# A change to a kernel

A Trainium2 kernel in Tile. Each change is traced through the code before it is run; then its result is given, and at the end why.

## The inputs

From the reference program:

~~~python
kernel_name = 'mk_seq_postln_d1_jaxref_r4_fa05a4'
~~~

The reference program's inputs, by name, type and shape:

~~~text
L0_attn_x: float32 [8, 1024, 256]
L0_attn_Wq: float32 [256, 256]
L0_attn_bq: float32 [256]
L0_attn_Wk: float32 [256, 256]
L0_attn_bk: float32 [256]
L0_attn_Wv: float32 [256, 256]
L0_attn_bv: float32 [256]
L0_attn_Wo: float32 [256, 256]
L0_attn_bo: float32 [256]
L0_ffn_router_w0: float32 [256, 32]
L0_ffn_wg0: float32 [32, 256, 128]
L0_ffn_wu0: float32 [32, 256, 128]
L0_ffn_wd0: float32 [32, 128, 256]
L0_ffn_router_w1: float32 [256, 32]
L0_ffn_wg1: float32 [32, 256, 128]
L0_ffn_wu1: float32 [32, 256, 128]
L0_ffn_wd1: float32 [32, 128, 256]
~~~

## The kernel

This version passes the check below. Parts that the changes do not touch are left out, as marked.

~~~python
from collections import defaultdict
from contextlib import ExitStack, nullcontext
import numpy as np
import concourse.bass as bass
import concourse.tile as tile
from concourse import mybir
from concourse.bass import ds, ts
from concourse.masks import make_identity
from concourse._compat import with_exitstack
F32 = mybir.dt.float32
BF16 = mybir.dt.bfloat16
I32 = mybir.dt.int32
U32 = mybir.dt.uint32
AF = mybir.ActivationFunctionType
ALU = mybir.AluOpType
AX = mybir.AxisListType
P = 128
B, L, D = 8, 1024, 256
H, DH = 16, 16
E, HID, TOPK = 32, 128, 2
NG = H // 4
NTB = L // P
NT = B * NTB
NU = B * NG
CAP = B * L
BLK = 256
NBLK = B * L * TOPK // BLK + E
EPS = 1e-5
SPU = 2 * NTB
SPB = NG * SPU
LEAD = 8
KQ = 96
QPARTS = (0, 1, 2, 0, 1, 0)
KPARTS = (0, 0, 0, 1, 1, 2)
def bc(ap, axis, n):
    ap = ap.unsqueeze(axis)
    shape = list(ap.shape)
    shape[axis] = n
    return ap.to_broadcast(shape)
@with_exitstack
def postln_attn_moe_kernel(ctx: ExitStack, tc: tile.TileContext, x, Wq, bq, Wk, bk, Wv, bv, Wo, bo,
                           rw0, wg0, wu0, wd0, rw1, wg1, wu1, wd1, rope, out):
    nc = tc.nc
    PSUM = bass.MemoryType.PSUM
    const = ctx.enter_context(tc.tile_pool(name="const", bufs=1))
    dram = ctx.enter_context(tc.tile_pool(name="dram", bufs=1, space=bass.MemoryType.DRAM))
    xs = [dram.tile([E * CAP, D], F32, name=f"xs{g}") for g in range(2)]
    ys = [dram.tile([NBLK * BLK, D], F32, name=f"ys{g}") for g in range(2)]
    yd = dram.tile([B * L, D], F32, name="yd")
# ... lines 50 to 56 stand in the diff
        return tc.keep_in_program_order(nc.sync.dma_start(dst, src))
    ident = const.tile([P, P], F32, name="ident")
    make_identity(nc, ident)
    identb = const.tile([P, P], BF16, name="identb")
    nc.vector.tensor_copy(identb, ident)
    ones = const.tile([P, P], F32, name="ones")
    nc.vector.memset(ones, 1.0)
    before = const.tile([P, P], F32, name="before")
    nc.gpsimd.memset(before, 1.0)
    nc.gpsimd.affine_select(out=before, in_=before, compare_op=ALU.is_gt, fill=0.0, base=0,
                            pattern=[[1, P]], channel_multiplier=-1)
    epsc = const.tile([P, 1], F32, name="epsc")
    nc.vector.memset(epsc, EPS)
    iota_e = const.tile([P, E], F32, name="iota_e")
    nc.gpsimd.iota(iota_e, pattern=[[1, E]], base=0, channel_multiplier=0,
                   allow_small_or_imprecise_dtypes=True)
    iota_r = const.tile([P, E], F32, name="iota_r")
    nc.gpsimd.iota(iota_r, pattern=[[BLK, E]], base=0, channel_multiplier=0,
                   allow_small_or_imprecise_dtypes=True)
    iota_p = const.tile([P, 1], F32, name="iota_p")
    nc.gpsimd.iota(iota_p, pattern=[[1, 1]], base=0, channel_multiplier=1,
                   allow_small_or_imprecise_dtypes=True)
    idx_all = const.tile([P, 2, B, 2 * NTB], F32, name="idx_all")
    rank_all = const.tile([P, 2, B, 2 * NTB], F32, name="rank_all")
    wt_all = const.tile([P, 2, B, 2 * NTB], F32, name="wt_all")
    pos_all = const.tile([P, 2, B, 2 * NTB], I32, name="pos_all")
    count = const.tile([P, 2 * E], F32, name="count")
    nc.vector.memset(count, 0.0)
    attn = ExitStack()
    wpool = attn.enter_context(tc.tile_pool(name="wpool", bufs=1))
    cs = wpool.tile([P, 2, L], F32, name="cs")
    wqT = wpool.tile([P, 2, 2, P], F32, name="wqT")
    wkT = wpool.tile([P, 2, 2, P], F32, name="wkT")
    wvT = wpool.tile([P, 2, D], F32, name="wvT")
    woT = wpool.tile([P, 2, D], F32, name="woT")
    wr = wpool.tile([P, 2, 2 * E], F32, name="wr")
    bqc = wpool.tile([P, 2], F32, name="bqc")
    bkc = wpool.tile([P, 2], F32, name="bkc")
    bob = wpool.tile([P, D], F32, name="bob")
    vt = [wpool.tile([P, NTB, H, DH + 1], F32, name=f"vt{i}") for i in range(2)]
    qs = [wpool.tile([KQ + 3, 4, L], BF16, name=f"qs{i}") for i in range(3)]
    ks = [wpool.tile([KQ + 3, 4, L], BF16, name=f"ks{i}") for i in range(3)]
# ... lines 99 to 105 stand in the diff
        return w8.tile([P, 2, L], F32, tag="w8", name=name)
    xin = {}
# ... lines 108 to 132 stand in the diff
                    nc.tensor.transpose(ps[:, ic, ts(oc, P)], wn[name][:, oc, ts(ic, P)], ident)
            for ic in range(2):
                if name in "qk":
                    for a in range(2):
                        nc.vector.tensor_copy(
                            dst[:, ic, a, :].rearrange("p (h i) -> p h i", h=H),
                            ps[:, ic, 0:D].rearrange("p (h a i) -> p h a i", a=2, i=DH // 2)[:, :, a, :])
                else:
                    nc.vector.tensor_copy(dst[:, ic, :], ps[:, ic, 0:D])
        bvr = wl.tile([P, 2, P], F32, name="bvr")
        for c in range(2):
            nc.vector.tensor_scalar_mul(bvr[:, c, :], ones, bvc[:, c : c + 1])
        ps = ps2("psbo")
        for c in range(2):
            nc.tensor.matmul(ps[:, 0, 0:D], bvr[:, c, :], woT[:, c, :], start=(c == 0), stop=(c == 1))
        nc.vector.tensor_tensor(bob, bo1, ps[:, 0, 0:D], ALU.add)
    for i in range(3):
        nc.gpsimd.memset(ks[i][KQ : KQ + 3, :, :], 1.0)
    for v in vt:
        nc.gpsimd.memset(v[:, :, :, DH:], 1.0)
    zero = wpool.tile([P, D], F32, name="zero")
    nc.gpsimd.memset(zero, 0.0)
# ... lines 155 to 160 stand in the diff
            xT[b] = wide(f"xT{b}")
        ps = ps2(f"psx{b}_{half}")
        for t in range(4):
            for ic in range(2):
                nc.tensor.transpose(ps[:, ic, ts(t, P)], xin[b][:, half * 4 + t, ts(ic, P)], ident)
        nc.scalar.copy(xT[b][:, :, ts(half, 512)], ps)
    def project_qk(b, op, half):
        if half == 0:
            raw[b, op] = wide(f"raw{b}_{op}")
        ps = ps2(f"psqk{b}_{op}_{half}")
        w, bias = ((wqT, bqc), (wkT, bkc))[op]
        for a in range(2):
            for ic in range(2):
                nc.tensor.matmul(ps[:, a, :], w[:, ic, a, :], xT[b][:, ic, ts(half, 512)],
                                 start=(ic == 0), stop=(ic == 1))
        for a in range(2):
            nc.scalar.activation(raw[b, op][:, a, ts(half, 512)], ps[:, a, :], AF.Identity,
                                 bias=bias[:, a : a + 1])
    def rotate(b, op, eng):
        r = raw.pop((b, op))
        t = wide(f"rt{b}_{op}")
        cos, sin = cs[:, 0, :], cs[:, 1, :]
        for a in range(2):
            eng.tensor_tensor(t[:, a, :], r[:, a, :], sin, ALU.mult)
        for a in range(2):
# ... lines 186 to 207 stand in the diff
        for t in range(4):
            for ic in range(2):
                nc.tensor.matmul(v4[:, t, :], xT[b][:, ic, ts(half * 4 + t, P)], wvT[:, ic, :],
                                 start=(ic == 0), stop=(ic == 1))
        nc.scalar.copy(vt[b % 2][:, ts(half, 4), :, 0:DH], v4.rearrange("p t (h i) -> p t h i", h=H))
    negm = {}
    def max_tile(m):
        u, k = divmod(m, 4 * NTB)
        t, j = divmod(k, 4)
        if k == 0:
            negm[u] = a2.tile([P, NTB, 4], F32, tag="negm", name=f"negm{u}")
        ps = ps2(f"psm{u}_{k}")
        for half in range(2):
            nc.tensor.matmul(ps[:, half, :], qs[u % 3][0:KQ, j, ts(t, P)],
                             ks[u % 3][0:KQ, j, ts(half, 512)], start=True, stop=True)
        nc.vector.tensor_reduce(negm[u][:, t, j : j + 1], ps.rearrange("p a n -> p (a n)"), AX.X,
                                ALU.max, negate=True)
    negp = {}
    def max_split(u):
        n = negm.pop(u)
        negp[u] = pt = a2.tile([P, NTB, 3, 4], BF16, tag="negp", name=f"negp{u}")
        nc.vector.tensor_copy(pt[:, :, 0, :], n)
        nc.vector.tensor_tensor(n, n, pt[:, :, 0, :], ALU.subtract)
        nc.vector.tensor_copy(pt[:, :, 1, :], n)
        nc.vector.tensor_tensor(pt[:, :, 2, :], n, pt[:, :, 1, :], ALU.subtract)
    def max_turn(u):
        pt = negp.pop(u)
        ps = p2.tile([P, L], BF16, tag="p2", name=f"psn{u}")
        for t in range(NTB):
            nc.tensor.transpose(ps[0:12, ts(t, P)], pt[:, t].rearrange("p s j -> p (s j)"), identb)
        nm = a2.tile([12, L], BF16, tag="nm", name=f"nm{u}")
        nc.scalar.copy(nm, ps[0:12, :])
        load(qs[u % 3][KQ : KQ + 3, :, :], nm)
    es = {}
    def score(u, s, j):
        half, c = divmod(s, NTB)
        if j == 0:
            es[u, s] = a3.tile([P, 4, 512], F32, tag="es", name=f"es{u}_{s}")
        ps = p1.tile([P, 512], F32, tag="p1", name=f"pss{u}_{s}_{j}")
        nc.tensor.matmul(ps, ks[u % 3][:, j, ts(c, P)], qs[u % 3][:, j, ts(half, 512)],
                         start=True, stop=True)
        nc.scalar.activation(es[u, s][:, j, :], ps, AF.Exp, scale=DH ** -0.5)
    def values(u, s):
        half, c = divmod(s, NTB)
        b, g = divmod(u, NG)
        e = es.pop((u, s))
        for j in range(4):
            nc.tensor.matmul(av[ds(32 * j, DH + 1), :], vt[b % 2][:, c, 4 * g + j, :], e[:, j, :],
                             start=(c == 0), stop=(c == NTB - 1))
        if c == NTB - 1:
            ev = a2.tile([P, 512], F32, tag="ev", name=f"ev{u}_{half}")
            nc.scalar.copy(ev, av)
            load(avd[b % 2][ts(g, 4), :, ts(half, 512)], ev)
    def layernorm_stats(pool, rows, n, name):
        st = pool.tile([P, n, 6], F32, tag="bst", name=f"bst{name}")
        mv = pool.tile([P, n, 2], F32, tag="mv", name=f"mv{name}")
        for i in range(n):
            nc.vector.bn_stats(st[:, i, :], rows[:, i, :])
            nc.vector.bn_aggr(mv[:, i, :], st[:, i, :])
# ... lines 267 to 301 stand in the diff
                                     start=(c == 0), stop=(c == 1))
# ... lines 303 to 397 stand in the diff
                    s = 2 * t + k
                    sca = nc.gpsimd.indirect_dma_start(
                        out=xs[g][:, :],
                        out_offset=bass.IndirectOffsetOnAxis(ap=self.spos[:, g, s : s + 1], axis=0),
                        in_=self.rows[:, t, :], in_offset=None)
# ... lines 403 to 430 stand in the diff
    for b in range(1, B):
        s0 = SPB * (b - 1) - 8
        at(s0 - 4, lambda b=b: load_x(b))
        for half in range(2):
            at(s0 + half, lambda b=b, h=half: make_xT(b, h))
            for op in range(2):
                at(s0 + 2 + 4 * op + 2 * half, lambda b=b, o=op, h=half: project_qk(b, o, h))
# ... lines 438 to 471 stand in the diff
        more = m < 4 * NTB * NU
        u, s = divmod(step, SPU)
        live = 0 <= step < NS
        if live:
            score(u, s, 0)
            score(u, s, 1)
        if more:
            max_tile(m)
        if live:
            score(u, s, 2)
            score(u, s, 3)
        if more:
            max_tile(m + 1)
        if step >= 1:
            values(*divmod(step - 1, SPU))
        run(step)
    for step in sorted(todo):
        run(step)
    attn.close()
    dp = ctx.enter_context(tc.tile_pool(name="dp", bufs=1))
    d2 = ctx.enter_context(tc.tile_pool(name="d2", bufs=2))
    nb = dp.tile([P, 2 * E], F32, name="nb")
    big = dp.tile([P, 2 * E, E], F32, name="big")
    nc.vector.tensor_tensor(big, bc(count, 2, E), bc(iota_r, 1, 2 * E), ALU.is_gt)
    nc.vector.tensor_reduce(nb, big, AX.X, ALU.add)
    ends = nb.rearrange("p (g e) -> p g e", g=2)
    step = 1
    while step < E:
        nxt = dp.tile([P, 2, E], F32, name=f"ends{step}")
        nc.vector.tensor_copy(nxt[:, :, 0:step], ends[:, :, 0:step])
        nc.vector.tensor_tensor(nxt[:, :, step:], ends[:, :, step:], ends[:, :, 0 : E - step], ALU.add)
        ends, step = nxt, 2 * step
    first = dp.tile([P, 2, E], F32, name="first")
    nc.vector.tensor_tensor(first, ends, nb.rearrange("p (g e) -> p g e", g=2), ALU.subtract)
    nc.vector.tensor_scalar_mul(first, first, float(BLK))
    cnt = count.rearrange("p (g e) -> p g e", g=2)
    nbv = nb.rearrange("p (g e) -> p g e", g=2)
    lim = dp.tile([P, 2, E], F32, name="lim")
    nc.vector.tensor_scalar(lim, cnt, float(-BLK), 0.0, op0=ALU.add, op1=ALU.max)
    thr = dp.tile([P, 2, E], F32, name="thr")
    nc.vector.tensor_scalar(thr, nbv, -1.0, float(BLK), op0=ALU.add, op1=ALU.mult)
    sh = dp.tile([P, 2, E], F32, name="sh")
    nc.vector.tensor_tensor(sh, thr, lim, ALU.subtract)
    blk = dp.tile([P, 2, 2], I32, name="blk")
    for g in range(2):
        o = dp.tile([P, E], F32, tag="bo", name=f"bo{g}")
        o2 = dp.tile([P, E], F32, tag="bo2", name=f"bo2{g}")
        v = dp.tile([P, 4], F32, tag="bv", name=f"bv{g}")
        nc.vector.tensor_scalar(o, ends[:, g, :], iota_p, None, op0=ALU.is_le)
        nc.vector.tensor_reduce(v[:, 0:1], o, AX.X, ALU.add)
        nc.vector.tensor_scalar_min(v[:, 0:1], v[:, 0:1], float(E - 1))
        nc.vector.tensor_scalar(o, iota_e, v[:, 0:1], None, op0=ALU.is_equal)
        nc.vector.tensor_tensor(o2, o, first[:, g, :], ALU.mult)
        nc.vector.tensor_reduce(v[:, 1:2], o2, AX.X, ALU.add)
        nc.vector.tensor_tensor(o2, o, lim[:, g, :], ALU.mult)
        nc.vector.tensor_reduce(v[:, 2:3], o2, AX.X, ALU.add)
        nc.vector.scalar_tensor_tensor(v[:, 1:2], iota_p, float(BLK), v[:, 1:2], op0=ALU.mult,
                                       op1=ALU.subtract)
        nc.vector.tensor_tensor(v[:, 1:2], v[:, 1:2], v[:, 2:3], ALU.min)
        nc.vector.scalar_tensor_tensor(v[:, 3:4], v[:, 0:1], float(CAP), v[:, 1:2], op0=ALU.mult,
                                       op1=ALU.add)
        nc.vector.tensor_copy(blk[:, g, 0:1], v[:, 0:1])
        nc.vector.tensor_copy(blk[:, g, 1:2], v[:, 3:4])
    yres = dp.tile([P, NT, D], F32, name="yres")
    for b in range(B):
        nc.scalar.dma_start(yres[:, ts(b, NTB), :], ydv[:, ts(b, NTB), :])
    for g in range(2):
        for b in range(0, B, 2):
            ix = idx_all[:, g, b : b + 2, :].rearrange("p b s -> p (b s)")
            rk = rank_all[:, g, b : b + 2, :].rearrange("p b s -> p (b s)")
            n = 4 * NTB
            oh = d2.tile([P, n, E], F32, tag="oh2", name=f"oh2{g}_{b}")
            nc.vector.tensor_tensor(oh, bc(ix, 2, E), bc(iota_e, 1, n), ALU.is_equal)
            look = []
            for i, tab in enumerate((first, thr, sh)):
                pr = d2.tile([P, n, E], F32, tag="pr", name=f"pr{g}_{b}_{i}")
                nc.gpsimd.tensor_tensor(pr, oh, bc(tab[:, g, :], 1, n), ALU.mult)
                sl = d2.tile([P, n], F32, tag=f"sl{i}", name=f"sl{g}_{b}_{i}")
                nc.vector.tensor_reduce(sl, pr, AX.X, ALU.add)
                look.append(sl)
            f, t, h = look
            nc.vector.tensor_tensor(t, rk, t, ALU.is_ge)
            nc.vector.tensor_tensor(h, h, t, ALU.mult)
            nc.vector.tensor_tensor(f, f, h, ALU.add)
            nc.vector.tensor_tensor(pos_all[:, g, b : b + 2, :].rearrange("p b s -> p (b s)"), f, rk,
                                    ALU.add)
    def slot(g, i, k):
        b, t = divmod(i, NTB)
        return bass.IndirectOffsetOnAxis(ap=pos_all[:, g, b, 2 * t + k : 2 * t + k + 1], axis=0)
    w3 = ctx.enter_context(tc.tile_pool(name="w3", bufs=4))
    m3 = ctx.enter_context(tc.tile_pool(name="m3", bufs=3))
    g6 = ctx.enter_context(tc.tile_pool(name="g6", bufs=8))
    px = ctx.enter_context(tc.tile_pool(name="px", bufs=2, space=PSUM))
    pg = ctx.enter_context(tc.tile_pool(name="pg", bufs=3, space=PSUM))
    py = ctx.enter_context(tc.tile_pool(name="py", bufs=2, space=PSUM))
    weights = ((wg0, wu0, wd0), (wg1, wu1, wd1))
    xload = []
    def block(g, n):
        nm = f"{g}_{n}"
        with tc.issue_after(xload[-4]) if len(xload) >= 4 else nullcontext():
            e = nc.sync.value_load(blk[n : n + 1, g, 0:1], min_val=0, max_val=E - 1)
            r0 = nc.sync.value_load(blk[n : n + 1, g, 1:2], min_val=0, max_val=E * CAP - BLK)
        wgu = w3.tile([P, 2, 2, HID], F32, tag="wgu", name=f"wgu{nm}")
        wdt = w3.tile([P, D], F32, tag="wd", name=f"wd{nm}")
        for i in range(2):
            nc.sync.dma_start(wgu[:, i, :, :].rearrange("p j f -> p (j f)"),
                              weights[g][i][ds(e, 1)].rearrange("e (p j) f -> p (e j f)", j=2))
        nc.sync.dma_start(wdt, weights[g][2][ds(e, 1)].rearrange("e p f -> p (e f)"))
        xb = m3.tile([P, 2, D], F32, tag="xb", name=f"xb{nm}")
        ld = nc.sync.dma_start(xb, xs[g][ds(r0, BLK), :].rearrange("(s p) d -> p s d", p=P))
        xload.append(ld.ins)
        ps = px.tile([P, 2, BLK], F32, tag="px", name=f"px{nm}")
        for j in range(2):
            for s in range(2):
                nc.tensor.transpose(ps[:, j, ts(s, P)], xb[:, s, j:D:2], ident)
        xbT = m3.tile([P, 2, BLK], F32, tag="xbT", name=f"xbT{nm}")
        nc.vector.tensor_copy(xbT, ps)
        pgu = pg.tile([P, 2, BLK], F32, tag="pgu", name=f"pgu{nm}")
# ... lines 590 to 592 left out
        hT = m3.tile([P, BLK], F32, tag="hT", name=f"hT{nm}")
        nc.scalar.activation(hT, pgu[:, 0, :], AF.Silu)
        nc.vector.tensor_tensor(hT, hT, pgu[:, 1, :], ALU.mult)
        pyt = py.tile([P, 2, D], F32, tag="py", name=f"py{nm}")
        for s in range(2):
            nc.tensor.matmul(pyt[:, s, :], hT[:, ts(s, P)], wdt, start=True, stop=True)
        yb = m3.tile([P, 2, D], F32, tag="yb", name=f"yb{nm}")
        nc.scalar.copy(yb, pyt)
        nc.scalar.dma_start(ys[g][ts(n, BLK), :].rearrange("(s p) d -> p s d", p=P), yb)
    def combine(g, i):
        b, t = divmod(i, NTB)
        for k in range(2):
            y = g6.tile([P, D], F32, tag="y", name=f"y{g}_{i}_{k}")
            nc.gpsimd.indirect_dma_start(out=y, out_offset=None, in_=ys[g][:, :], in_offset=slot(g, i, k))
            nc.vector.scalar_tensor_tensor(yres[:, i, :], y, wt_all[:, g, b, 2 * t + k : 2 * t + k + 1],
                                           yres[:, i, :], op0=ALU.mult, op1=ALU.add)
# ... lines 609 to 617 left out
    for i in range(0, NT, 4):
        for j in range(i, i + 4):
            combine(1, j)
        rows = yres[:, i : i + 4, :]
        mv = layernorm_stats(m3, rows, 4, f"f{i}")
        o = m3.tile([P, 4, D], F32, tag="o", name=f"o{i}")
        for j in range(4):
            nc.vector.tensor_scalar(o[:, j, :], rows[:, j, :], mv[:, j, 0:1], mv[:, j, 1:2],
                                    op0=ALU.subtract, op1=ALU.mult)
        nc.sync.dma_start(ov[:, i : i + 4, :], o)
def rope_table():
    inv = np.float32(1.0) / np.float32(10000.0) ** (np.arange(0, DH, 2, dtype=np.float32) / np.float32(DH))
    freqs = np.outer(inv, np.arange(L, dtype=np.float32))
    rows = np.stack([np.cos(freqs), np.sin(freqs)], axis=1).astype(np.float32)
    return np.ascontiguousarray(np.tile(rows, (H, 1, 1)))
# ... lines 633 to 635 left out
def kernel(**inputs):
# ... lines 637 to 643 left out
    args.append(nc.dram_tensor("out_0_dram", (B, L, D), F32, kind="ExternalOutput").ap())
# ... lines 645 to 648 left out
~~~

## The check

Each version is built for the chip and then run in the instruction-level simulator with its race detector on. The run must end, and the outputs must be finite and agree with the reference within bounds. A version can fail by a data race, a semaphore race, a deadlock, NaN or inf, wrong values, a read of memory that it has not written, or a refusal by the build. The simulator fills memory that was never written with NaN and refuses most reads of bytes that still belong to an earlier tile. Tile gives a tile its slot at its first write; tiles of one tag take their slots in the order in which the code first writes them, while other ready work may be reordered; a deadlock over slots is found when the kernel is built. The race detector takes semaphore waits and drains, with what follows from them, as order. Queue order serves between TensorE's matmuls and transposes, except in the row-tile case below; on another engine it does not order a compute instruction's write after an earlier compute instruction's read, whatever the distance. It also counts as data races, when nothing orders them, two engines on one PSUM bank and 32-partition quadrant, reads included; two matmuls from different row tiles of one tiling mode into one bank and quadrant; and two Pool instructions in which different Q7 cores both read or both write the same 16 partitions, the cores being counted from each operand's start partition. A wait on an engine's compute instruction covers its earlier compute instructions. Most reads of SBUF or PSUM bytes last written under another tensor's name are refused, padding included.

## Change 1, to the kernel above

~~~diff
--- before.py
+++ after.py
@@ -50,7 +50,7 @@
     qd = [dram.tile([H, 6, DH // 2, 2 * L], BF16, name=f"qd{i}") for i in range(2)]
     kd = [dram.tile([H, 6, DH // 2, 2 * L], BF16, name=f"kd{i}") for i in range(2)]
     avd = [dram.tile([H, 32, L], F32, name=f"avd{i}") for i in range(2)]
-    rzd = [dram.tile([P, P], F32, name=f"rzd{i}") for i in range(2)]
+    rzd = [dram.tile([P, 64], F32, name=f"rzd{i}") for i in range(2)]
     xv = x.rearrange("b l d -> (b l) d").rearrange("(t p) d -> p t d", p=P)
     ydv = yd.rearrange("(t p) d -> p t d", p=P)
     def load(dst, src):
@@ -99,7 +99,8 @@
     p2 = attn.enter_context(tc.tile_pool(name="p2", bufs=2, space=PSUM))
     p1 = attn.enter_context(tc.tile_pool(name="p1", bufs=3, space=PSUM))
     pa = attn.enter_context(tc.tile_pool(name="pa", bufs=1, space=PSUM))
-    w8 = attn.enter_context(tc.tile_pool(name="w8", bufs=5))
+    w8 = attn.enter_context(tc.tile_pool(name="w8", bufs=4))
+    w4 = attn.enter_context(tc.tile_pool(name="w4", bufs=3))
     def ps2(name):
         return p2.tile([P, 2, 512], F32, tag="p2", name=name)
     def wide(name):
@@ -108,25 +109,29 @@
     def load_x(b):
         xin[b] = w8.tile([P, NTB, D], F32, tag="w8", name=f"xin{b}")
         load(xin[b], xv[:, ts(b, NTB), :])
-    load_x(0)
     av = pa.tile([P, 512], F32, name="av")
     nc.vector.memset(av, 0.0)
     with tc.tile_pool(name="wload", bufs=1) as wl:
         wn = {}
-        for name, w in (("q", Wq), ("k", Wk), ("v", Wv), ("o", Wo)):
+        for name in "kqvo":
             wn[name] = wl.tile([P, 2, D], F32, name=f"w{name}")
-            nc.scalar.dma_start(wn[name], w.rearrange("(c p) i -> p c i", p=P))
-        for v, dst in ((bq, bqc), (bk, bkc)):
+        w = {"q": Wq, "k": Wk, "v": Wv, "o": Wo}
+        for name in "kq":
+            nc.scalar.dma_start(wn[name], w[name].rearrange("(c p) i -> p c i", p=P))
+        load_x(0)
+        for v, dst in ((bk, bkc), (bq, bqc)):
             for a in range(2):
                 nc.scalar.dma_start(dst[:, a : a + 1], v.rearrange("(h a i) -> a h i", a=2, i=DH // 2)[a])
-        nc.scalar.dma_start(cs, rope)
+        load(cs, rope)
+        for name in "vo":
+            load(wn[name], w[name].rearrange("(c p) i -> p c i", p=P))
         bvc = wl.tile([P, 2], F32, name="bvc")
-        nc.scalar.dma_start(bvc, bv.rearrange("(c p) -> p c", p=P))
+        load(bvc, bv.rearrange("(c p) -> p c", p=P))
         bo1 = wl.tile([P, D], F32, name="bo1")
-        nc.scalar.dma_start(bo1, bo.partition_broadcast(P))
-        for g, w in enumerate((rw0, rw1)):
-            nc.scalar.dma_start(wr[:, :, ts(g, E)], w.rearrange("(c p) e -> p c e", p=P))
-        for name, dst in (("q", wqT), ("k", wkT), ("v", wvT), ("o", woT)):
+        load(bo1, bo.partition_broadcast(P))
+        for g, r in enumerate((rw0, rw1)):
+            load(wr[:, :, ts(g, E)], r.rearrange("(c p) e -> p c e", p=P))
+        for name, dst in (("k", wkT), ("q", wqT), ("v", wvT), ("o", woT)):
             ps = ps2(f"wT{name}")
             for ic in range(2):
                 for oc in range(2):
@@ -155,6 +160,11 @@
     a1 = attn.enter_context(tc.tile_pool(name="a1", bufs=1))
     a2 = attn.enter_context(tc.tile_pool(name="a2", bufs=2))
     a3 = attn.enter_context(tc.tile_pool(name="a3", bufs=3))
+    ptp = attn.enter_context(tc.tile_pool(name="ptp", bufs=4))
+    def zeros(g, q):
+        dst = xs[g].rearrange("(e n) d -> n e d", e=E)
+        for i in range(BLK // P):
+            load(dst[ts(i, P), ts(q, 8), :], bc(zero, 1, 8))
     xT, raw, tmp = {}, {}, {}
     def make_xT(b, half):
         if half == 0:
@@ -186,22 +196,21 @@
             eng.tensor_tensor(r[:, a, :], r[:, a, :], cos, ALU.mult)
         eng.tensor_tensor(r[:, 0, :], r[:, 0, :], t[:, 1, :], ALU.subtract)
         eng.tensor_tensor(r[:, 1, :], r[:, 1, :], t[:, 0, :], ALU.add)
-        pt = a1.tile([P, 3, 2, L], BF16, tag="pt", name=f"pt{b}_{op}")
-        raw[b, op] = pt
-        eng.tensor_copy(pt[:, 0], r)
-        eng.tensor_tensor(r, r, pt[:, 0], ALU.subtract)
-        eng.tensor_copy(pt[:, 1], r)
-        eng.tensor_tensor(pt[:, 2], r, pt[:, 1], ALU.subtract)
-    def store_parts(b, op):
-        pt = raw.pop((b, op))
+        h, m, l = raw[b, op] = [ptp.tile([P, 2, L], BF16, tag="pt", name=f"pt{b}_{op}_{i}") for i in range(3)]
+        eng.tensor_copy(h, r)
+        eng.tensor_tensor(r, r, h, ALU.subtract)
+        eng.tensor_copy(m, r)
+        eng.tensor_tensor(l, r, m, ALU.subtract)
+    def store_parts(b, op, heads):
+        pt = raw[b, op]
         dst, parts = ((qd, QPARTS), (kd, KPARTS))[op]
-        for i, part in enumerate(parts):
-            load(dst[b % 2][:, i], pt[:, part].rearrange("p a t -> p (a t)"))
-    def load_stack(u):
+        rows = ds(heads.start * 8, len(heads) * 8)
+        for i in sorted(range(6), key=lambda i: parts[i]):
+            load(dst[b % 2][heads.start : heads.stop, i], pt[parts[i]][rows].rearrange("p a t -> p (a t)"))
+    def load_stack(u, op):
         b, g = divmod(u, NG)
-        for src, dst in ((qd, qs), (kd, ks)):
-            load(dst[u % 3][0:KQ],
-                              src[b % 2][ts(g, 4)].rearrange("h b i (a t) -> (b i a) h t", a=2))
+        src, dst = ((qd, qs), (kd, ks))[op]
+        load(dst[u % 3][0:KQ], src[b % 2][ts(g, 4)].rearrange("h b i (a t) -> (b i a) h t", a=2))
     def project_v(b, half):
         ps = ps2(f"psv{b}_{half}")
         v4 = ps.rearrange("p a (c d) -> p (a c) d", d=D)
@@ -267,35 +276,37 @@
         nc.scalar.activation(mv[:, :, 1], mv[:, :, 1], AF.Sqrt, bias=epsc)
         nc.vector.reciprocal(mv[:, :, 1], mv[:, :, 1])
         return mv
-    S = 2 * NTB
+    NH = NTB // 2
+    S = 2 * NH
     class Tail:
-        def __init__(self, b):
-            self.b = b
+        def __init__(self, b, half):
+            self.b, self.half = b, half
+            self.nm = f"{b}_{half}"
+            self.tiles = ds(b * NTB + half * NH, NH)
+            self.slots = ts(half, S)
         def load_rows(self):
-            b = self.b
-            self.rows = a2.tile([P, NTB, D], F32, tag="rows", name=f"rows{b}")
-            load(self.rows, xv[:, ts(b, NTB), :])
+            self.rows = a2.tile([P, NH, D], F32, tag="rows", name=f"rows{self.nm}")
+            load(self.rows, xv[:, self.tiles, :])
         def add_bo(self):
-            nc.gpsimd.tensor_tensor(self.rows, self.rows, bc(bob, 1, NTB), ALU.add)
+            nc.gpsimd.tensor_tensor(self.rows, self.rows, bc(bob, 1, NH), ALU.add)
         def sums(self):
-            b = self.b
-            self.z = a1.tile([P, P], F32, tag="z", name=f"z{b}")
-            load(self.z, avd[b % 2][:, DH, :].rearrange("h (t n) -> h t n", n=P))
-            self.at = wide(f"at{b}")
+            src = avd[self.b % 2][:, :, ts(self.half, 512)]
+            self.z = a1.tile([P, 64], F32, tag="z", name=f"z{self.nm}")
+            load(self.z, src[:, DH, :].rearrange("h (t n) -> h t n", n=64))
+            self.at = w4.tile([P, 2, 512], F32, tag="w4", name=f"at{self.nm}")
             for c in range(2):
-                load(self.at[:, c, :], avd[b % 2][ts(c, 8), 0:DH, :])
+                load(self.at[:, c, :], src[ts(c, 8), 0:DH, :])
         def inverse(self):
-            b = self.b
+            rz = rzd[self.half]
             nc.vector.reciprocal(self.z, self.z)
-            load(rzd[b % 2], self.z)
-            self.rz = wide(f"rz{b}")
+            load(rz, self.z)
+            self.rz = w4.tile([P, 2, 512], F32, tag="w4", name=f"rz{self.nm}")
             for c in range(2):
-                src = rzd[b % 2].rearrange("(h t) n -> h (t n)", h=H)[ts(c, 8)]
-                load(self.rz[:, c, :], bc(src, 1, DH))
+                load(self.rz[:, c, :], bc(rz.rearrange("(h t) n -> h (t n)", h=H)[ts(c, 8)], 1, DH))
         def scale(self):
             nc.vector.tensor_tensor(self.at, self.at, self.rz, ALU.mult)
         def out_proj(self, t):
-            ps = ps2(f"pso{self.b}_{t}")
+            ps = ps2(f"pso{self.nm}_{t}")
             for i in range(2):
                 for c in range(2):
                     nc.tensor.matmul(ps[:, i, 0:D], self.at[:, c, ts(t + i, P)], woT[:, c, :],
@@ -303,95 +314,89 @@
             r = self.rows[:, t : t + 2, :]
             nc.vector.tensor_tensor(r, ps[:, :, 0:D], r, ALU.add)
         def stats(self):
-            self.mv = layernorm_stats(a2, self.rows, NTB, f"a{self.b}")
+            self.mv = layernorm_stats(a2, self.rows, NH, f"a{self.nm}")
         def norm(self):
-            for i in range(NTB):
+            for i in range(NH):
                 nc.gpsimd.tensor_scalar(self.rows[:, i, :], self.rows[:, i, :], self.mv[:, i, 0:1],
                                         self.mv[:, i, 1:2], op0=ALU.subtract, op1=ALU.mult)
         def keep(self):
-            load(ydv[:, ts(self.b, NTB), :], self.rows)
-        def logits(self, half):
-            b = self.b
-            if half == 0:
-                self.lg = a1.tile([P, NTB, 2 * E], F32, tag="lg", name=f"lg{b}")
-            ps = ps2(f"pst{b}_{half}")
-            for t in range(4):
+            load(ydv[:, self.tiles, :], self.rows)
+        def logits(self):
+            ps = ps2(f"pst{self.nm}")
+            for t in range(NH):
                 for ic in range(2):
-                    nc.tensor.transpose(ps[:, ic, ts(t, P)], self.rows[:, half * 4 + t, ts(ic, P)], ident)
-            yT = a1.tile([P, 2, 512], F32, tag="scr", name=f"yT{b}_{half}")
+                    nc.tensor.transpose(ps[:, ic, ts(t, P)], self.rows[:, t, ts(ic, P)], ident)
+            self.yT = yT = w4.tile([P, 2, 512], F32, tag="w4", name=f"yT{self.nm}")
             nc.scalar.copy(yT, ps)
-            pl = ps2(f"psl{b}_{half}")
-            for t in range(4):
+        def logits_b(self):
+            self.lg = a1.tile([P, NH, 2 * E], F32, tag="lg", name=f"lg{self.nm}")
+            pl = ps2(f"psl{self.nm}")
+            for t in range(NH):
                 for ic in range(2):
-                    nc.tensor.matmul(pl[:, 0, ts(t, 2 * E)], yT[:, ic, ts(t, P)], wr[:, ic, :],
+                    nc.tensor.matmul(pl[:, 0, ts(t, 2 * E)], self.yT[:, ic, ts(t, P)], wr[:, ic, :],
                                      start=(ic == 0), stop=(ic == 1))
-            nc.scalar.copy(self.lg[:, ts(half, 4), :].rearrange("p t e -> p (t e)"), pl[:, 0, 0 : 8 * E])
+            nc.scalar.copy(self.lg.rearrange("p t e -> p (t e)"), pl[:, 0, 0 : NH * 2 * E])
         def softmax(self):
             lg = self.lg.rearrange("p t (g e) -> p (t g) e", g=2)
-            m = a1.tile([P, S], F32, tag="rm", name=f"rm{self.b}")
+            m = a1.tile([P, S], F32, tag="rm", name=f"rm{self.nm}")
             nc.vector.tensor_reduce(m, lg, AX.X, ALU.max)
             nc.vector.tensor_tensor(lg, lg, bc(m, 2, E), ALU.subtract)
             nc.scalar.activation(lg, lg, AF.Exp)
             nc.vector.tensor_reduce(m, lg, AX.X, ALU.add)
             nc.vector.reciprocal(m, m)
             nc.vector.tensor_tensor(lg, lg, bc(m, 2, E), ALU.mult)
-        def top(self, q):
-            if q == 0:
-                self.m8 = a1.tile([P, S, 8], F32, tag="m8", name=f"m8{self.b}")
-                self.i8 = a1.tile([P, S, 8], U32, tag="i8", name=f"i8{self.b}")
+        def top(self):
+            self.m8 = a1.tile([P, S, 8], F32, tag="m8", name=f"m8{self.nm}")
+            self.i8 = a1.tile([P, S, 8], U32, tag="i8", name=f"i8{self.nm}")
             lg = self.lg.rearrange("p t (g e) -> p (t g) e", g=2)
-            for s in range(4 * q, 4 * q + 4):
+            for s in range(S):
                 nc.vector.max(self.m8[:, s, :], lg[:, s, :])
                 nc.vector.max_index(self.i8[:, s, :], self.m8[:, s, :], lg[:, s, :])
         def chosen(self):
             b = self.b
             def by_group(a):
-                return a[:, :, b, :].rearrange("p g (t k) -> p g t k", k=2)
+                return a[:, :, b, self.slots].rearrange("p g (t k) -> p g t k", k=2)
             def by_group8(a):
                 return a[:, :, 0:2].rearrange("p (t g) k -> p g t k", g=2)
             for g in range(2):
-                nc.gpsimd.tensor_copy(by_group(idx_all)[:, g], by_group8(self.i8)[:, g])
+                nc.vector.tensor_copy(by_group(idx_all)[:, g], by_group8(self.i8)[:, g])
                 nc.gpsimd.tensor_scalar_mul(by_group(wt_all)[:, g], by_group8(self.m8)[:, g], 0.5)
-            self.oh = oh = a1.tile([P, 2, S, E], F32, tag="scr", name=f"oh{b}")
+            self.oh = oh = a1.tile([P, 2, S, E], F32, tag="oh", name=f"oh{self.nm}")
             for g in range(2):
-                nc.vector.tensor_tensor(oh[:, g], bc(idx_all[:, g, b, :], 2, E), bc(iota_e, 1, S),
-                                        ALU.is_equal)
+                nc.vector.tensor_tensor(oh[:, g], bc(idx_all[:, g, b, self.slots], 2, E),
+                                        bc(iota_e, 1, S), ALU.is_equal)
         def ranks_a(self):
-            b = self.b
             oh = self.oh.rearrange("p g (t k) e -> p g t k e", k=2)
-            self.c = c = a1.tile([P, NTB, 2, E], F32, tag="lg", name=f"rc{b}")
-            self.cum = cum = a1.tile([P, NTB + 1, 2 * E], F32, tag="rcum", name=f"rcum{b}")
+            self.c = c = a1.tile([P, NH, 2, E], F32, tag="rc", name=f"rc{self.nm}")
+            self.cum = cum = a1.tile([P, NH + 1, 2 * E], F32, tag="rcum", name=f"rcum{self.nm}")
             for g in range(2):
-                nc.gpsimd.tensor_tensor(c[:, :, g, :], oh[:, g, :, 0, :], oh[:, g, :, 1, :], ALU.add)
+                nc.vector.tensor_tensor(c[:, :, g, :], oh[:, g, :, 0, :], oh[:, g, :, 1, :], ALU.add)
             cf = c.rearrange("p t g e -> p t (g e)")
-            nc.gpsimd.memset(cum[:, 0, :], 0.0)
-            for t in range(NTB):
-                nc.gpsimd.tensor_tensor(cum[:, t + 1, :], cum[:, t, :], cf[:, t, :], ALU.add)
+            nc.vector.memset(cum[:, 0, :], 0.0)
+            for t in range(NH):
+                nc.vector.tensor_tensor(cum[:, t + 1, :], cum[:, t, :], cf[:, t, :], ALU.add)
         def ranks_b(self):
             b, oh, c, cum = self.b, self.oh, self.c, self.cum
-            ps = ps2(f"psk{b}")
-            flat = ps[:, 0, :]
+            ps = ps2(f"psk{self.nm}")
+            n = NH * 2 * E
+            flat = ps[:, 0, 0:n]
             nc.tensor.matmul(flat, before, c.rearrange("p t g e -> p (t g e)"), start=True, stop=False)
-            nc.tensor.matmul(flat, ones, cum[:, 0:NTB, :].rearrange("p t e -> p (t e)"),
+            nc.tensor.matmul(flat, ones, cum[:, 0:NH, :].rearrange("p t e -> p (t e)"),
                              start=False, stop=True)
-            nc.tensor.matmul(ps[:, 1, 0 : 2 * E], ones, cum[:, NTB, :], start=True, stop=True)
+            nc.tensor.matmul(ps[:, 1, 0 : 2 * E], ones, cum[:, NH, :], start=True, stop=True)
             r = c.rearrange("p t g e -> p t (g e)")
-            nc.vector.tensor_tensor(r, flat.rearrange("p (t e) -> p t e", t=NTB), bc(count, 1, NTB),
+            nc.vector.tensor_tensor(r, flat.rearrange("p (t e) -> p t e", t=NH), bc(count, 1, NH),
                                     ALU.add)
             nc.vector.tensor_tensor(count, count, ps[:, 1, 0 : 2 * E], ALU.add)
-        def ranks_c(self):
-            b, oh, c = self.b, self.oh, self.c
+            spos = self.spos = a1.tile([P, 2, S], I32, tag="spos", name=f"spos{self.nm}")
             for g in range(2):
                 o = oh[:, g].rearrange("p (t k) e -> p t k e", k=2)
                 for k in range(2):
-                    nc.gpsimd.tensor_tensor(o[:, :, k, :], o[:, :, k, :], c[:, :, g, :], ALU.mult)
-        def ranks_d(self):
-            b, oh = self.b, self.oh
-            spos = self.spos = a1.tile([P, 2, S], I32, tag="spos", name=f"spos{b}")
-            for g in range(2):
-                nc.vector.tensor_reduce(rank_all[:, g, b, :], oh[:, g], AX.X, ALU.add)
-                nc.vector.scalar_tensor_tensor(spos[:, g, :], idx_all[:, g, b, :], float(CAP),
-                                               rank_all[:, g, b, :], op0=ALU.mult, op1=ALU.add)
+                    nc.vector.tensor_tensor(o[:, :, k, :], o[:, :, k, :], c[:, :, g, :], ALU.mult)
+                rk = rank_all[:, g, b, self.slots]
+                nc.vector.tensor_reduce(rk, oh[:, g], AX.X, ALU.add)
+                nc.vector.scalar_tensor_tensor(spos[:, g, :], idx_all[:, g, b, self.slots], float(CAP), rk,
+                                               op0=ALU.mult, op1=ALU.add)
         def scatter(self, t):
             for g in range(2):
                 for k in range(2):
@@ -403,28 +408,25 @@
                     tc.declare_no_dep(sca.ins, group=f"scatter{g}", reason="each row has a slot of its own")
                     tc.add_to_no_dep_group(f"scatter{g}", sca.ins)
         def tasks(self):
-            yield -5, self.load_rows
-            yield -3, self.add_bo
+            yield -6, self.load_rows
+            yield -4, self.add_bo
             yield 0, self.sums
             yield 2, self.inverse
-            yield 5, self.scale
-            for i in range(NTB // 2):
-                yield 8 + 2 * i, lambda i=i: self.out_proj(2 * i)
-            yield 16, self.stats
-            yield 17, self.norm
-            yield 20, self.keep
-            yield 22, lambda: self.logits(0)
-            yield 24, lambda: self.logits(1)
-            yield 26, self.softmax
-            for q in range(4):
-                yield 28 + q, lambda q=q: self.top(q)
-            yield 32, self.chosen
-            yield 34, self.ranks_a
-            yield 38, self.ranks_b
-            yield 39, self.ranks_c
-            yield 41, self.ranks_d
-            for t in range(NTB):
-                yield 43 + 2 * t, lambda t=t: self.scatter(t)
+            yield 4, self.scale
+            yield 5, lambda: self.out_proj(0)
+            yield 7, lambda: self.out_proj(2)
+            yield 9, self.stats
+            yield 10, self.norm
+            yield 12, self.keep
+            yield 13, self.logits
+            yield 14, self.logits_b
+            yield 15, self.softmax
+            yield 17, self.top
+            yield 18, self.chosen
+            yield 19, self.ranks_a
+            yield 20, self.ranks_b
+            for t in range(NH):
+                yield 22 + 2 * t, lambda t=t: self.scatter(t)
     todo = defaultdict(list)
     def at(step, task):
         todo[step].append(task)
@@ -438,34 +440,38 @@
             at(SPB * (b - 1) + 2 + 2 * half, lambda b=b, h=half: project_v(b, h))
         for op in range(2):
             at(s0 + 6 + 6 * op, lambda b=b, o=op: rotate(b, o, nc.gpsimd))
-            at(s0 + 20 + 14 * op, lambda b=b, o=op: store_parts(b, o))
+            at(s0 + 20 + 14 * op, lambda b=b, o=op: store_parts(b, o, range(H)))
     for u in range(2, NU):
-        at(SPU * (u - 2), lambda u=u: load_stack(u))
+        for op in range(2):
+            at(SPU * (u - 2), lambda u=u, o=op: load_stack(u, o))
     for u in range(NU):
         at(SPU * u - LEAD, lambda u=u: max_split(u))
         at(SPU * u - LEAD + 1, lambda u=u: max_turn(u))
     for b in range(B):
-        for s, task in Tail(b).tasks():
-            at(SPB * (b + 1) + s, task)
+        for half in range(2):
+            for s, task in Tail(b, half).tasks():
+                at(SPB * (b + 1) - NTB * (1 - half) + 1 + s, task)
     def run(step):
         for task in todo.pop(step, []):
             task()
     for half in range(2):
         make_xT(0, half)
-    for op in range(2):
+    for op in (1, 0):
         for half in range(2):
             project_qk(0, op, half)
+    for op in (1, 0):
         rotate(0, op, nc.vector)
-        store_parts(0, op)
-    load_stack(0)
-    load_stack(1)
+        store_parts(0, op, range(4))
+        load_stack(0, op)
+    for op in (1, 0):
+        store_parts(0, op, range(4, H))
+    for op in (1, 0):
+        load_stack(1, op)
     for half in range(2):
         project_v(0, half)
-    for g in range(2):
-        for e0 in range(0, E, 8):
-            load(xs[g].rearrange("(e n) d -> n e d", e=E)[0:P, e0 : e0 + 8, :], bc(zero, 1, 8))
-            load(xs[g].rearrange("(e n) d -> n e d", e=E)[P : 2 * P, e0 : e0 + 8, :],
-                              bc(zero, 1, 8))
+    for i in range(8):
+        g, q = divmod(i, 4)
+        at(8 * i, lambda g=g, q=q: zeros(g, q))
     NS = SPU * NU
     for step in range(-SPU - LEAD, NS + 1):
         m = 2 * (step + SPU + LEAD)
~~~

### Trace

1. The hunks in order:
 - `rzd` becomes `[P, 64]`.
 - `w8` goes from 5 to 4 buffers, and pool `w4` with 3 is new.
 - Weight loading is reordered, some of it moved from the scalar queue to `load`, and `load_x(0)` comes later.
 - Pool `ptp` with 4 buffers and the helper `zeros` are new.
 - `rotate` writes three separate `pt` tiles instead of one triple tile. `store_parts` takes a head range and no longer pops `raw`. `load_stack` takes an `op`.
 - `Tail` works on half a batch, with tags `z`, `w4`, `lg`, `oh`, `rc`, `rcum`, `spos`, `m8`, `i8` at half size.
 - The task steps are compressed.
 - The prologue is reordered, k before q, with head group 0 stored first. The zeroing of `xs` moves to steps 0 to 56.

2. `rzd` and `sums`. `src = avd[...][:, :, ts(half, 512)]`, and `src[:, DH, :].rearrange("h (t n) -> h t n", n=64)` gives 16 x 8 x 64, which is 128 rows of 64 and matches `z`. `inverse` reads `rz` as `"(h t) n -> h (t n)"`, 16 x 512, takes 8 heads and broadcasts to 16 rows each: 128 x 512, matching `self.rz[:, c, :]`. The index is `self.half`, so one buffer is shared by all batches for that half; the tensor keeps its name, so Tile tracks the overlap. Shapes close.

3. Weight loading. `wn` tiles are created in order k, q, v, o, and every one is filled before its transpose: k and q by `nc.scalar.dma_start`, v and o by `load`. `w` is a dict with the four names, and the later loop uses `name, dst` and `wn[name]`. `bvc`, `bo1`, `wr` and `cs` all still get a load. No byte lacks a writer here.

4. `w8` with four slots in the prologue. First writes in code order are xin0, xT0, raw0_1, raw0_0, rt0_1, rt0_0. Tile 5, `rt0_1`, needs a slot: xin0's last reader is the second `make_xT(0, half)`, which stands before it and depends on nothing later. `rt0_0` is tile 6 and needs one of xT0 (held until `project_v(0)`), raw0_1 or rt0_1. `raw0_1` and `rt0_1` are done once `eng.tensor_tensor(l, r, m, ALU.subtract)` of op 1 has run, and that needs only three `pt` slots. This pool does not block.

5. `ptp` with four slots. Question: how many `pt` tiles are alive at once in the prologue? The lines are `h, m, l = raw[b, op] = [ptp.tile([P, 2, L], BF16, tag="pt", ...) for i in range(3)]`, so each `rotate` takes three tiles of one tag. The prologue is:
 - `rotate(0, 1)`, `store_parts(0, 1, range(4))`, `load_stack(0, 1)`;
 - `rotate(0, 0)`, `store_parts(0, 0, range(4))`, `load_stack(0, 0)`;
 - `store_parts(0, 1, range(4, H))`, `store_parts(0, 0, range(4, H))`.
Tiles are first written as h1, m1, l1 (slots 0 to 2), then h0 (slot 3), then m0 and l0. m0 is the fifth tile and needs the release of an earlier one.

6. Which tile can be released before m0? A release comes after all accessors of a tile. h1, m1 and l1 are each read by `store_parts(0, 1, range(4))` and again by `store_parts(0, 1, range(4, H))`: with `KPARTS = (0, 0, 0, 1, 1, 2)` all three parts are sent in both calls. h0 is read by `store_parts(0, 0, range(4))` and by the later `range(4, H)` call as well. So the earliest release is h1's, after the first three loads of `store_parts(0, 1, range(4, H))`.

7. Can those loads run before m0 is written? Every one goes through `load`, whose body is `return tc.keep_in_program_order(nc.sync.dma_start(dst, src))`. The order kept is the order of the code. Between `load_stack(0, 1)` and `store_parts(0, 1, range(4, H))` stand the six loads of `store_parts(0, 0, range(4))`. With `QPARTS = (0, 1, 2, 0, 1, 0)` and the sort by part, they go i = 0, 3, 5 (h0), then 1, 4 (m0), then 2 (l0). The fourth reads m0.

8. The chain closes on itself. The write `eng.tensor_copy(m, r)` for op 0 waits for a slot. The slot comes from h1, whose last reader is a load in `store_parts(0, 1, range(4, H))`. That load is kept behind the load of m0 in `store_parts(0, 0, range(4))`. That load reads m0, which is not yet written. Reordering other ready work does not break it, because no member of the ring is ready and the loads may not pass one another. Six live tiles face four slots; the scheduler stops when the kernel is built.

9. Steady state of `ptp`, briefly. For b >= 1, `rotate` op 0 is at s0 + 6, `store_parts` op 0 at s0 + 20, `rotate` op 1 at s0 + 12 and its store at s0 + 34. Op 1's second tile waits for op 0's h, whose last readers come at s0 + 20 and depend on nothing of op 1. That passes; only the split prologue locks.

10. The zeroing. `at(8 * i, ...)` for i = 0 to 7 runs at steps 0 to 56, with `dst[ts(i, P), ts(q, 8), :]` covering 256 rows of each of 8 experts per call, both groups in all. The first scatter is for `Tail(0, 0)`: 64 - 8 + 1 + 22 = step 79, after step 56 in the code. The order is kept by Tile's tracking on `xs`.

11. `Tail` in halves. `NH` = 4, `S` = 8; `pl` takes 4 x 64 = 256 columns, `flat` 256, and `ps[:, 1, 0:64]` lies in the other bank, so its `start=True` clears nothing of `flat`. `w4` holds at, rz and yT in turn: three tiles, three slots. `Tail(b, 0)` starts at 64(b+1) - 7, after `values` has stored half 0 of the last head group at run(64(b+1) - 8); `out_proj` uses t = 0 and 2 of four tiles. Nothing found.

12. Weighing. Storage shrinks in most tags, so a space refusal is not expected. The data paths of the new `Tail` check out. The ring in steps 5 to 8 is met on every schedule, in the prologue and before any simulation, so the forecast is that the build finds a deadlock over the slots of tag `pt`.

Verdict before the run: it deadlocks (chance of passing: 4 in 100).

### Result

The version deadlocked.

~~~text
DeadlockException: Deadlock detected!
Tile rcum0_1_3301 (needed by I-3304, InstMemset from kernel.py::375) is waiting for a slot of tag 'rcum' of pool 'a1' (bufs=1); all of that tag's slots are held by rcum0_0_2981.
Tile pt0_0_1_299 (needed by I-303, InstTensorCopy from kernel.py::202) is waiting for a slot of tag 'pt' of pool 'ptp' (bufs=4); all of that tag's slots are held by pt0_0_0_298, pt0_1_0_277, pt0_1_1_278, pt0_1_2_279.
If the tiles on a line above must be live at the same time, raise bufs= for their tag or give some of them another tag.
  line 651, in kernel: with tile.TileContext(nc) as tc:
~~~

## Trying a fix

Steps 5 to 8 found this: `pt0_0_1_299` is m0, and the four holders are h0, h1, m1, l1. `rcum0_1_3301` merely waits downstream behind `rcum0_0_2981`. A repair needs six slots; five leave l0 stuck, and storing op 1 whole would delay group 0.

~~~diff
--- before.py
+++ after.py
@@ -161,5 +161,5 @@
     a2 = attn.enter_context(tc.tile_pool(name="a2", bufs=2))
     a3 = attn.enter_context(tc.tile_pool(name="a3", bufs=3))
-    ptp = attn.enter_context(tc.tile_pool(name="ptp", bufs=4))
+    ptp = attn.enter_context(tc.tile_pool(name="ptp", bufs=6))
     def zeros(g, q):
         dst = xs[g].rearrange("(e n) d -> n e d", e=E)
~~~

Both prologue rotations can then write all their parts before any release, so no kept load waits for a later one. Two slots add 8 KiB per partition: the printed attention tiles grow from 201568 to 209760 bytes, against about 212992 usable. That margin is narrow but positive. The `rcum` wait should vanish, since `ranks_b` can then release its tile. A race first visible in simulation is the remaining risk. Chance of passing: 80 in 100.

The patched version passed the check.

The run confirms that six slots of `pt` clear the build and that the whole patched version passes; it was not run on a chip. The byte totals, and the claim that five slots would stay stuck, rest on counting alone. The patch cures the fault and gives up 8 KiB per partition, not an overlap or any part of the change. The sentence "A repair needs six slots" holds only for the prologue order as it stands: storing all heads of op 1 before the loads of op 0, which the try itself weighs, would be another repair.

## Why change 1 failed

A tile's slot comes free only after its last accessor, and loads of one queue that, as here on `nc.sync`, all pass through `tc.keep_in_program_order` may not overtake one another. So, where the last accessors of a tag's tiles are such kept loads, the tag needs a slot for every tile that is read by a kept load standing ahead of the first load that releases one. Both halves of the rule come from the code and from Tile's slot release.

Before the change, `rotate` wrote one triple tile, and `store_parts(0, op)` sent all its heads at once before the next `rotate`, so its last readers stood ahead of any load of the next tile.

On a chip. The build stops while the instructions are being ordered, so no program exists and nothing reaches a chip.

The trace in hindsight. The forecast was right, and steps 5 to 8 decided it.

Step 11 is false in "`Tail(b, 0)` starts at 64(b+1) - 7": `load_rows` is yielded at -6, so the tail starts at 64(b+1) - 13; `sums` is the task that falls at 64(b+1) - 7. Step 1 is false in "at half size" for `rcum`, which goes from `NTB + 1` rows to `NH + 1`, nine to five. The verdict rests on neither.

Step 11 did not walk `rcum`, which the message also names. The patched version keeps that tag as it was, so no separate lock of `rcum` stands. That pass also bears out, for this check, the findings on `w8`, `w4` and the zeroing. Step 9's count is for four slots in steady state, and the patched version has six.

To carry over. When tiles share a tag and the DMAs that read them keep program order, count the live tiles at each new first write. Then check that the last reader which frees a slot does not stand behind a load of the tile that is waiting.
